# A change to a kernel

A Trainium2 kernel in Tile for eight cores. Each change is traced through the code before it is run; then its result is given, and at the end why.

## The inputs

From the reference program:

~~~python
kernel_name = 'mk_macaron_d1_jaxref_r8_2dbc9f'
~~~

The reference program's inputs, by name, type and shape, before any split over the cores:

~~~text
L0_attn_q: bfloat16 [2, 512, 512]
L0_attn_w_qkv: bfloat16 [6144, 512]
L0_attn_w_dense: bfloat16 [512, 4096]
L0_ffn_gate_w: bfloat16 [16, 512]
L0_ffn_w_gate_up: bfloat16 [16, 256, 512]
L0_ffn_w_down: bfloat16 [16, 512, 128]
L0_ffn_shared_w_gate_up: bfloat16 [1024, 512]
L0_ffn_shared_w_down: bfloat16 [512, 512]
~~~

## The kernel

This version passes the check below. Parts that the changes do not touch are left out, as marked.

~~~python
from concourse import mybir
import concourse.bass as bass
from concourse.masks import make_identity, make_causal_mask
BF = mybir.dt.bfloat16
F32 = mybir.dt.float32
AF = mybir.ActivationFunctionType
ALU = mybir.AluOpType
AX = mybir.AxisListType
EIGHT = ("core_a", "core_b", "hbm")
def input_shard_spec():
    return {
        "L0_attn_q": (None, EIGHT, None),
        "L0_attn_w_dense": (None, EIGHT),
        "L0_ffn_w_gate_up": (EIGHT, None, None),
        "L0_ffn_w_down": (EIGHT, None, None),
        "L0_ffn_shared_w_down": (None, EIGHT),
    }
class Op:
    __slots__ = (
        "costs", "fn", "reads", "writes", "uses", "new", "lat", "preds", "succs", "level", "start", "end", "eng", "idx",
        "group", "table", "where", "xfer", "slot_at",
    )
class Scheduler:
    LAT = {"PE": 0.24, "V": 0.13, "S": 0.16, "P": 0.15, "D": 2.0, "Q": 0.0}
    TABLE = 1.28
    PRE, POST = 0.4, 0.36
    def __init__(self, slots):
        self.ops = []
        self.slots = slots
        self.writer = {}
        self.tag_of = {}
        self.users = {}
        self.group = None
    def op(self, costs, fn, r=(), w=(), use=(), new=(), xfer=None, table=None):
        o = Op()
        o.costs, o.fn, o.reads, o.writes, o.new = costs, fn, list(r), list(w), list(new)
        o.uses = list(use) + [key for _, key in o.new]
        o.xfer, o.table, o.group = xfer, table, self.group
        o.lat = None if xfer is None else self.PRE + xfer + self.POST
        o.idx = len(self.ops)
        for tag, key in o.new:
            self.tag_of[key] = tag
        for key in o.uses:
            self.users.setdefault(key, []).append(o)
        o.preds = []
        for key in o.reads:
            o.preds += self.writer[key]
        for key in o.writes:
            self.writer.setdefault(key, []).append(o)
        for key in use:
            first = self.users[key][0]
            if first is not o:
                o.preds.append(first)
        o.preds = list({id(p): p for p in o.preds}.values())
        self.ops.append(o)
        return o
    def latency(self, o, eng, to):
        if o.lat is not None:
            return o.lat
        if eng == "PE" and to == "PE":
            return 0.0
        return self.LAT[eng]
# ... lines 63 to 76 left out
    def run(self, prio):
# ... lines 78 to 87 left out
        while ready:
# ... lines 89 to 128 left out
            for key in o.uses:
                slot_held[key][0] = max(slot_held[key][0], o.end)
                left[key] -= 1
                if left[key] == 0:
# ... lines 133 to 138 left out
        order.sort(key=lambda o: o.start)
        return order, max(o.end for o in order)
def c_pe(*cols):
    return {"PE": sum(max(c, 64) for c in cols) / 1950.0 + 0.003 * len(cols)}
def c_v(n):
    return n / 960.0 + 0.065
def c_v2(n):
    return n / 1920.0 + 0.065
def c_s(n):
    return n / 1200.0 + 0.055
SLOTS = {
    "sc": 3, "mm": 2, "tp": 2, "ex": 1,
    "sg": 3, "t1": 3, "act": 3, "p": 6, "pT": 3,
}
BIAS = {
    ("ffn0", 0): 45.1, ("ffn0", 1): -7.05, ("attn", 0): -9.31, ("attn", 1): -10.61, ("ffn1", 0): -10.46, ("ffn1", 1): -60,
}
class Kernel:
    def __init__(self, tc, ins, outs):
        self.tc, self.nc, self.ins, self.out = tc, tc.nc, ins, outs[0]
        self.S = Scheduler(SLOTS)
        self.T = {}
        self.n = 0
    def const(self, name, shape, dt):
        self.T[name] = self.cp.tile(shape, dt, name=name)
        return self.T[name]
    def take(self, tag, key, slot):
        shape, dt, pool = {
            "sc": ([128, 512], F32, self.ps),
            "mm": ([128, 512], F32, self.ps),
            "tp": ([128, 1024], BF, self.ps),
            "ex": ([128, 512], F32, self.ps),
            "sg": ([128, 512], F32, self.wk),
            "t1": ([128, 512], F32, self.wk),
            "act": ([128, 512], BF, self.wk),
            "p": ([128, 512], BF, self.wk),
            "pT": ([128, 4, 4, 128], BF, self.wk),
        }[tag]
        self.T[key] = pool.tile(shape, dt, name=f"{tag}{slot}", bufs=1)
    def op(self, costs, fn, r=(), w=(), use=(), new=(), xfer=None, table=None):
        def emit(o):
            for tag, key in new:
                if key not in self.T:
                    self.take(tag, key, o.where[key])
            fn(o.eng)
        return self.S.op(costs, emit, r, w, use, new, xfer, table)
    def copy(self, eng, out, in_):
        if eng == "V":
            self.nc.vector.tensor_copy(out, in_)
        elif eng == "P":
            self.nc.gpsimd.tensor_copy(out, in_)
        else:
            self.nc.scalar.copy(out, in_)
    def buffers(self):
        shapes = {}
# ... lines 194 to 204 left out
        for q in range(4):
            shapes["part", q] = [128, 512]
        self.X = {}
        for key, shape in shapes.items():
            self.X[key] = self.cp.tile(shape, BF, name="x_" + "_".join(map(str, key)))[:]
        self.weights = {key: self.X[key] for key in self.X if key[0] in ("c0", "c1")}
        for key, ap in self.weights.items():
            self.X[key] = ap[0:32]
        rows = self.cp.tile([128, 8, 512], BF, name="x_rows")
# ... lines 214 to 221 left out
        for r in range(3):
            for b in range(2):
                if r == 2:
                    self.sources[r, b] = self.sources[0, b]
                else:
                    self.sources[r, b] = self.cp.tile([128, 4, 512], BF, name=f"src{r}{b}")
        return list(self.X.values())
    def transfer(self, key):
        return {"c0": 0.18, "c1": 0.09, "part": 0.364, "rows": 0.364}.get(key[0], 1.456)
    def send(self, key, src, r, dst=None, **pattern):
        def fn(eng):
            buf = self.X[key]
            sem = self.cc.sems[self.slot[key]]
            inc = self.cc.remote_dma_broadcast_einops(dst(buf) if dst else buf, src(), remote_sem=sem, **pattern)
            self.cc.wait_inc(sem, inc, acquire=[buf])
        self.op({"P": 0.1}, fn, r=r, w=[("X", key)], xfer=self.transfer(key))
    def send_sum(self, r, b):
        src, dst = self.sources[r, b], self.X["rs", r, b]
        def ready(eng):
            signal = self.cc.sems[self.signal[r, b]]
            inst = self.cc.remote_sem_update_broadcast(signal, release_for_reading=[src[:]])
            self.cc.wait_inc(signal, inst.ins.remote_sem_inc(), block_collective=True, acquire=[])
            sem = self.cc.sems[self.slot["rs", r, b]]
            inc = self.cc.remote_dma_broadcast_einops(
                dst, src[:].rearrange("p t h -> p (t h)"), remote_sem=sem, reduce="R (S p) (q f) -> S (p q) f",
                sizes=dict(p=16, q=8), op=ALU.add,
            )
            self.cc.wait_inc(sem, inc, acquire=[dst], acquire_for_writing=[src[:]])
        self.op({"P": 0.6}, ready, r=[("src", r, b)], w=[("X", ("rs", r, b))], xfer=2.913)
    def load(self, key, fn, nbytes, r=()):
        self.op({"D": nbytes / 330e3 + 0.02}, lambda eng: fn(), r=r, w=[key])
    def loads(self):
        nc, ins = self.nc, self.ins
        T = self.T
# ... lines 256 to 259 left out
        wd = ins["L0_ffn_w_down"]
        dma = nc.sync.dma_start
        self.const("x", [128, 512], BF)
        self.const("g_n", [16, 512], BF)
        self.const("gu_n", [128, 4, 512], BF)
        self.const("sgu_n", [128, 512], BF)
        self.const("dn_n", [128, 2, 4, 128], BF)
        self.const("sd_n", [128, 4, 64], BF)
        self.const("xr", [128, 2, 256], BF)
        self.const("qkv_n", [128, 6, 512], BF)
        self.const("wd_n", [128, 4, 512], BF)
        self.load("x", lambda: dma(out=T["x"][:], in_=x.rearrange("b t h -> (b t) h")), 131072)
        for i in range(2):
# ... lines 273 to 284 left out
            lambda: dma(out=T["sd_n"][:], in_=ins["L0_ffn_shared_w_down"].rearrange("(j p) i -> p j i", p=128)),
            65536,
        )
        def shared(m):
            if m == 0:
                self.pid = nc.sync.partition_id()
            dma(out=T["sgu_n"][m * 64 : m * 64 + 64, :], in_=sgu[bass.ds(self.pid * 64 + 512 * m, 64), :])
        for m in range(2):
            self.load("sgu_n", lambda m=m: shared(m), 65536)
        self.load("xr", lambda: dma(out=T["xr"][:], in_=x.rearrange("b t (g f) -> (t g) b f", g=2)), 131072)
    def attention_loads(self):
        nc, ins, T = self.nc, self.ins, self.T
        wq = ins["L0_attn_w_qkv"]
        dma = nc.sync.dma_start
        def hold(eng):
            a = self.X["ag0", 0]
            nc.gpsimd.tensor_copy(T["qkv_n"][:, :, 0:1], a[:, 0, 0:6].unsqueeze(2))
            nc.gpsimd.tensor_copy(T["wd_n"][:, :, 0:1], a[:, 0, 0:4].unsqueeze(2))
        self.op({"P": 0.2}, hold, r=[("X", ("ag0", 0))], w=["hold"])
        for key, lo, n in (("k", 4096, 128), ("v", 5120, 128), ("q", 0, 512)):
            m = {"q": 0, "k": 4, "v": 5}[key]
            def fn(lo=lo, n=n, m=m):
                dma(
                    out=T["qkv_n"][:, m : m + n // 128, :],
                    in_=wq[bass.ds(self.pid * n + lo, n), :].rearrange("(n p) h -> p n h", p=128),
                )
            self.load((key, "w_n"), fn, n * 1024, r=["hold"])
        self.load(
            "wd_n",
            lambda: dma(out=T["wd_n"][:], in_=ins["L0_attn_w_dense"].rearrange("(j p) c -> p j c", p=128)),
            524288,
            r=["hold"],
        )
    def identity(self):
        nc, T = self.nc, self.T
        self.const("ident", [128, 128], BF)
        self.const("mhalf", [128, 1], F32)
        def ident(eng):
            make_identity(nc, T["ident"][:])
            nc.gpsimd.memset(T["mhalf"][:], -0.5)
        self.op({"P": 0.7}, ident, w=["ident", "mhalf"])
    def constants(self):
        nc, T = self.nc, self.T
        for name, shape, dt in (
            ("identh", [128, 128], BF), ("ones", [128, 128], BF), ("mask", [128, 128], BF), ("identf", [128, 128], F32),
            ("swapf", [128, 128], F32), ("evenf", [128, 64], F32), ("sel", [128, 2, 128], BF), ("id2", [32, 16], BF), ("zero", [128, 16], BF), ("blocks", [128, 16], BF),
        ):
            self.const(name, shape, dt)
        for b in range(2):
            self.const(f"act2{b}", [128, 512], BF)
        def fill(key, ap, value, n, r=("ag0_src",)):
            self.op({"P": n / 1150.0 + 0.03}, lambda eng: nc.gpsimd.memset(ap(), value), r=r, w=[key])
        self.op({"V": 0.14}, lambda eng: nc.vector.memset(T["ones"][:], 1.0), w=["ones"])
        fill("sel0", lambda: T["sel"][:], 0.0, 256)
        fill("zero", lambda: T["zero"][:], 0.0, 16)
        for b in range(2):
            fill(("act2", b), lambda b=b: T[f"act2{b}"][64:128, :], 0.0, 512)
        fill("sdT", lambda: T["sdT"][64:128, :], 0.0, 512)
        for key in (("c0", 0), ("c0", 1), ("c1", 0), ("c1", 1)):
            for lo, hi in ((32, 64), (64, 128)):
                w = self.weights["c0",][:, key[1], :] if key[0] == "c0" else self.weights[key]
                fill(("cz", key), lambda w=w, lo=lo, hi=hi: w[lo:hi, :], 0.0, 512)
        self.op(
            {"P": 0.4}, lambda eng: make_causal_mask(nc, T["mask"][:], mask_val=-1e30), r=["ag0_src"], w=["mask"]
        )
        def vec_consts(eng):
            nc.vector.tensor_scalar(T["identh"][:], T["ident"][:], 0.5, None, op0=ALU.mult)
            nc.vector.tensor_copy(T["identf"][:], T["ident"][:])
            pairs = lambda key: T[key][:].rearrange("p (w g) -> p w g", g=2)
            for g in range(2):
                nc.vector.tensor_copy(pairs("swapf")[:, :, g], pairs("ident")[:, :, 1 - g])
            nc.vector.tensor_copy(T["evenf"][:], pairs("ident")[:, :, 0])
            nc.vector.tensor_reduce(
                T["blocks"][:], T["identh"][:].rearrange("k (r p) -> k p r", p=16), axis=AX.X, op=ALU.max
            )
            nc.vector.tensor_add(T["id2"][:], T["ident"][0:32, 0:16], T["ident"][0:32, 16:32])
        self.op({"V": 1.2}, vec_consts, r=["ident", "ag0_src"], w=["vconst"])
        def sel(eng):
            vpid = nc.vector.partition_id()
            for e in range(2):
                nc.vector.tensor_copy(
                    T["sel"][0:32, e, :], T["id2"][:, bass.ds(vpid * 2 + e, 1)].to_broadcast([32, 128])
                )
        self.op({"V": 0.6}, sel, r=["vconst", "sel0"], w=["sel"])
    def keep_warm(self, order):
        nc, T = self.nc, self.T
        pe = [o for o in order if o.eng == "PE"]
        fillers = []
        last = 0.0
        for i, o in enumerate(pe):
            gap = o.start - last
            if gap > 0.25 and last > 3.0:
                for q in pe[i:]:
                    if q.new and q.slot_at <= last:
                        break
                else:
                    q = None
                n = int((gap - 0.1) / 0.07)
                if q is not None:
                    fillers.append((last, q, n))
            last = o.end
        def fill(q, n):
            tag, key = q.new[0]
            if key not in T:
                self.take(tag, key, q.where[key])
            bank = T[key][:].bitcast(F32) if tag == "tp" else T[key][:]
            for _ in range(n):
                nc.tensor.matmul(bank[:, 0:128], lhsT=T["ident"][:], rhs=T["ident"][:], start=True, stop=True)
        todo = [(o.start, 1, lambda o=o: o.fn(o)) for o in order]
        todo += [(t, 0, lambda q=q, n=n: fill(q, n)) for t, q, n in fillers]
        todo.sort(key=lambda x: x[:2])
        for _, _, fn in todo:
            fn()
    def transposes(self, key, r, blocks, out, cols, cost_scale=1.0):
        nc, T = self.nc, self.T
        tp = ("tp", key)
        def pe(eng):
            t = T[tp]
            for i, blk in enumerate(blocks()):
                n, m = blk.shape[0], blk.shape[1]
                nc.tensor.transpose(t[0:m, i * 128 : i * 128 + n], blk, T["ident"][0:n, 0:n])
        self.op(c_pe(*[128] * cols), pe, r=list(r) + ["ident"], w=[tp], new=[("tp", tp)])
        self.op(
            {"V": c_v2(128 * cols), "S": c_s(128 * cols)},
            lambda eng: self.copy(eng, *out(T[tp])),
            r=[tp],
            w=[key],
            use=[tp],
        )
    def ffn_tiles(self):
        for name, shape in (
            ("guT", [128, 4, 512]), ("sguT", [128, 4, 128]), ("dnT", [128, 2, 512]), ("sdT", [128, 512]), ("gT", [128, 4, 16]),
        ):
            self.const(name, shape, BF)
    def ffn_weights(self):
        T = self.T
        def rows(dst, src_key, src, m, key):
            self.transposes(
                key,
                [src_key] + ([] if key == ("guT", 0) else ["first"]),
                lambda: [src()[:, kk * 128 : kk * 128 + 128] for kk in range(4)],
                lambda t: (T[dst][:, :, m * 128 : m * 128 + 128], t[:, 0:512].rearrange("p (k c) -> p k c", k=4)),
                4,
            )
        self.rows = rows
        for m in range(4):
            rows("guT", ("gu_n", m // 2), lambda m=m: T["gu_n"][:, m, :], m, ("guT", m))
        rows("sguT", "sgu_n", lambda: T["sgu_n"][:], 0, "sguT")
        for e in range(2):
# ... lines 434 to 447 left out
    def attention_weights(self):
        T = self.T
        self.const("qkvT", [128, 4, 768], BF)
        self.const("wdT", [128, 4, 512], BF)
        for m in (4, 0, 5, 1, 2, 3):
            src = {4: "k", 5: "v"}.get(m, "q")
            self.rows("qkvT", (src, "w_n"), lambda m=m: T["qkv_n"][:, m, :], m, ("qkvT", m))
        for h in range(4):
            self.transposes(
# ... lines 457 to 462 left out
    def first_norm(self):
        nc, T = self.nc, self.T
# ... lines 465 to 467 left out
        ):
            self.const(name, shape, dt)
        def stats(eng):
            nc.vector.bn_stats(T["st0"][:], T["x"][:])
            nc.vector.bn_aggr(T["mv0"][:], T["st0"][:])
            nc.vector.tensor_scalar(T["ve0"][:], T["mv0"][:, 1:2], 1e-5, None, op0=ALU.add)
# ... lines 474 to 487 left out
        )
        tp = ("tp", "first")
        def turn(eng):
            for kk in range(4):
                nc.tensor.transpose(
                    T[tp][:].bitcast(BF)[:, kk * 128 : kk * 128 + 128], T["xn0"][:, kk * 128 : kk * 128 + 128], T["ident"][:]
                )
        self.op({"PE": 0.43}, turn, r=["n0", "ident"], w=[tp, "first"], new=[("mm", tp)])
        for b in range(2):
            self.op(
                {"VS"[b]: (c_v2 if b == 0 else c_s)(256)},
                lambda eng, b=b: self.copy(
                    eng, T["ag0_src"][:, b, :, :],
                    T[tp][:].bitcast(BF)[:, 0:512].rearrange("p (k b t) -> p b k t", k=4, b=2)[:, b, :, :],
                ),
                r=[tp], w=["ag0_src", ("ag0_src", b)], use=[tp],
            )
        for b in range(2):
            self.send(("ag0", b), lambda b=b: T["ag0_src"][:, b, :, :], [("ag0_src", b)], repeat="R p c t -> S p c (R t)")
    def first_route(self):
        nc, T = self.nc, self.T
# ... lines 509 to 523 left out
        def pe(eng):
            lg = T[ex]
            for kk in range(4):
                nc.tensor.matmul(lg[:, 0:16], lhsT=T["xT"][:, kk, :], rhs=T["gT"][:, kk, :], start=kk == 0, stop=kk == 3)
            for kk in range(4):
                nc.tensor.matmul(lg[:, 16:32], lhsT=T["ones"][:], rhs=T["gT"][:, kk, :], start=kk == 0, stop=kk == 3)
        self.op(c_pe(*[64] * 8), pe, r=["xT", "gT", "ones"], w=["lg0"], new=[("ex", ex)])
        for name, shape in (("gsum", [128, 16]), ("l0", [128, 16])):
            self.const(name, shape, F32)
        def logits(eng):
            nc.vector.tensor_copy(T["gsum"][:], T[ex][:, 16:32])
            self.logits("l0", 128, T[ex][:, 0:16], T["mv0"][:, 0:1], T["rstd0"][:])
# ... lines 536 to 540 left out
    def logits(self, dst, n, raw, mean, rstd):
        nc, T = self.nc, self.T
        out = T[dst][0:n, :]
        nc.vector.scalar_tensor_tensor(
            out=out, in0=T["gsum"][0:n, :], scalar=mean, in1=raw, op0=ALU.mult, op1=ALU.subtract, reverse1=True
        )
        nc.vector.tensor_scalar(out, out, rstd, None, op0=ALU.mult)
    def route(self, name, ex, logits, r, n):
        nc, T = self.nc, self.T
# ... lines 550 to 552 left out
        ):
            self.const(nm + name, shape, dt)
        t = lambda nm: T[nm + name]
        def top(eng):
            nc.vector.max(t("m8")[0:n, :], logits())
            nc.vector.tensor_scalar(
                t("nmid")[0:n, :], t("m8")[0:n, 0:1], t("m8")[0:n, 1:2], -0.5, op0=ALU.add, op1=ALU.mult
            )
            nc.vector.tensor_scalar(t("msk")[0:n, :], logits(), t("m8")[0:n, 1:2], 0.5, op0=ALU.is_ge, op1=ALU.mult)
# ... lines 562 to 565 left out
            r=[("top", name)],
            w=[("th", name)],
            use=[ex],
            table=("exp", "silu"),
        )
        def weights(eng):
            nc.vector.scalar_tensor_tensor(
                out=t("cw")[0:n, :], in0=t("th")[0:n, :], scalar=1.0, in1=t("msk")[0:n, :], op0=ALU.add, op1=ALU.mult
            )
            nc.vector.tensor_copy(t("cc")[0:n, 0:16], t("cw")[0:n, :])
            nc.vector.tensor_sub(t("cc")[0:n, 16:32], t("cw")[0:n, :], t("cc")[0:n, 0:16])
        self.op({"V": 0.55}, weights, r=[("th", name)], w=[("cc", name)])
        region = lambda: T[ex][0:32, 128:192].bitcast(BF)[:, 0:n]
        self.op(
            c_pe(128),
            lambda eng: nc.tensor.transpose(region(), t("cc")[0:n, :], T["ident"][0:n, 0:n]),
            r=[("cc", name)],
            w=[("ccT", name)],
            use=[ex],
        )
        self.op(
            {"V": 0.13},
            lambda eng: nc.vector.tensor_copy(t("cT")[:, 0:n], region()),
            r=[("ccT", name)],
            w=[("cT", name)],
            use=[ex],
        )
    def by_tile(self, s, b, out, *ins):
        if (s, b) != (1, 1):
            return (out, *ins)
        return (
            out.rearrange("i (q s p) -> i s q p", q=4, s=8),
            *[x.rearrange("i (s q p) -> i s q p", s=8, q=4) for x in ins],
        )
    def ffn(self, s, b):
        nc, T, X = self.nc, self.T, self.X
        if s == 0:
            xkey, ckey = ("X", ("ag0", b)), ("X", ("c0",))
            xk = lambda kk: X["ag0", b][:, kk, :]
            cT = lambda: self.weights["c0",][:, b, :]
        else:
            xkey, ckey = ("X", ("ag", 1, b)), ("X", ("c1", b))
            xk = lambda kk: X["ag", 1, b][:, kk, :]
            cT = lambda: self.weights["c1", b]
        ckeys = [ckey, ("cz", ("c0" if s == 0 else "c1", b))]
        for e in (0, 1, 2):
            g, u, sg, t1, a, cb = [(nm, s, b, e) for nm in ("g", "u", "sg", "t1", "act", "cb")]
            def proj(eng, key, wt, lo):
                for kk in range(4):
                    nc.tensor.matmul(T[key][:], lhsT=T[wt][:, kk, lo : lo + 128], rhs=xk(kk), start=kk == 0, stop=kk == 3)
            if e < 2:
                self.op(
                    c_pe(*[512] * 4), lambda eng, g=g, e=e: proj(eng, g, "guT", e * 256), r=[xkey, ("guT", 2 * e)], w=[g],
                    new=[("sc", g)],
                )
                self.op(
                    c_pe(*[512] * 4), lambda eng, u=u, e=e: proj(eng, u, "guT", e * 256 + 128), r=[xkey, ("guT", 2 * e + 1), g],
                    w=[u], new=[("sc", u)],
                )
                self.op(
                    c_pe(512),
                    lambda eng, cb=cb, e=e: nc.tensor.matmul(
                        T[cb][:].bitcast(F32), lhsT=T["sel"][:, e, :], rhs=cT(), start=True, stop=True
                    ),
                    r=ckeys + ["sel", u], w=[cb], new=[("tp", cb)],
                )
                self.op(
                    {"S": c_s(512)}, lambda eng, g=g, sg=sg: nc.scalar.activation(T[sg][:], T[g][:], AF.Silu), r=[g], w=[sg],
                    use=[g], new=[("sg", sg)], table=("silu",),
                )
                self.op(
                    {"V": c_v(512)}, lambda eng, u=u, sg=sg, t1=t1: nc.vector.tensor_mul(T[t1][:], T[u][:], T[sg][:]),
                    r=[u, sg], w=[t1], use=[u, sg], new=[("t1", t1)],
                )
                self.op(
                    {"V": c_v(512)},
                    lambda eng, a=a, t1=t1, cb=cb: nc.vector.tensor_mul(*self.by_tile(s, b, T[a][:], T[cb][:].bitcast(F32), T[t1][:])),
                    r=[t1, cb], w=[a], use=[t1, cb], new=[("act", a)],
                )
            else:
                self.op(
                    c_pe(*[512] * 4), lambda eng, g=g: proj(eng, g, "sguT", 0), r=[xkey, "sguT"], w=[g], new=[("sc", g)]
                )
                self.op(
                    {"S": c_s(512)},
                    lambda eng, g=g, sg=sg: nc.scalar.activation(T[sg][0:64, :], T[g][0:64, :], AF.Silu),
                    r=[g], w=[sg], use=[g], new=[("sg", sg)], table=("silu",),
                )
                self.op(
                    {"V": c_v(512)},
                    lambda eng, g=g, sg=sg: nc.vector.tensor_mul(
                        *self.by_tile(s, b, T[f"act2{b}"][0:64, :], T[g][64:128, :], T[sg][0:64, :])
                    ),
                    r=[sg, ("act2", b)] + ([("ffn_done", 0, b)] if s else []), w=[a], use=[g, sg],
                )
        acts = [("act", s, b, e) for e in range(3)]
        def down(eng, o, t):
            ws = (T["dnT"][:, 0, :], T["dnT"][:, 1, :], T["sdT"][:])
            av = (T[acts[0]], T[acts[1]], T[f"act2{b}"])
            for i in (2, 0, 1):
                cols = slice(t * 128, t * 128 + 128) if (s, b) == (1, 1) else slice(t, None, 4)
                nc.tensor.matmul(T[o][:], lhsT=av[i][:, cols], rhs=ws[i], start=i == 2, stop=i == 1)
        self.project_out(0 if s == 0 else 2, b, down, 3, acts + [("dnT", 0), ("dnT", 1), "sdT"], acts[:2])
        self.S.writer.setdefault(("ffn_done", s, b), []).extend(self.S.writer[("src", 0 if s == 0 else 2, b)])
    def project_out(self, r, b, mm, n, reads, use):
        nc, T = self.nc, self.T
        src = self.sources[r, b]
        for t in range(4):
            o = ("o", r, b, t)
            self.op(c_pe(*[512] * n), lambda eng, o=o, t=t: mm(eng, o, t), r=reads, w=[o], use=use, new=[("mm", o)])
            self.op(
                {"V": c_v(512), "S": c_s(512)},
                lambda eng, o=o, t=t: self.copy(eng, src[:, t, :], T[o][:]),
                r=[o], w=[("src", r, b)], use=[o],
            )
            if (r, b) == (2, 1):
                self.send(
                    ("part", t), lambda t=t: src[:, t, :], [("src", r, b)], rearrange="R (S p) f -> S (R p) f",
                    sizes=dict(p=16),
                )
        if (r, b) != (2, 1):
            self.send_sum(r, b)
    def output(self, b):
        nc, T, X = self.nc, self.T, self.X
        if b == 0:
            y = self.const("y", [128, 256], BF)
            self.op(
                {"V": 0.34},
                lambda eng: nc.vector.scalar_tensor_tensor(
                    out=y[:], in0=X["rs", 2, 0], scalar=0.5, in1=T["xs_1_0"][:], op0=ALU.mult, op1=ALU.add
                ),
                r=[("X", ("rs", 2, 0)), ("acc", 1, 0)], w=["y"],
            )
            self.send(("ag", 2, 0), lambda: y[:], ["y"], repeat="R p f -> S p R f")
            rows = self.out[0].rearrange("(r t) (g f) -> (t g) r f", r=8, g=2)
            self.op({"D": 1.56}, lambda eng: nc.sync.dma_start(out=rows, in_=X["ag", 2, 0]), r=[("X", ("ag", 2, 0))])
            return
        for q in range(4):
            acc = ("yq", q)
            y = self.const(f"y{q}", [16, 512], BF)
            def residual(eng, q=q, acc=acc):
                out = T[acc][0:16, :]
                nc.tensor.matmul(out, lhsT=T["zero"][:], rhs=T["guT"][:, 0, :], start=True, stop=False)
                for g in range(2):
                    pick = T["ident"][:, q * 32 + g : q * 32 + 32 : 2]
                    for part in ("xhi_1_1", "xlo_1_1"):
                        nc.tensor.matmul(out[:, g * 256 : g * 256 + 256], lhsT=pick, rhs=T[part][:], start=False, stop=False)
            self.op(
                c_pe(512, *[256] * 4), residual, r=[("xhi", 1, 1), ("xlo", 1, 1), "zero", ("src", 2, 1)], w=[("yr", q)],
                new=[("sc", acc)],
            )
            self.op(
                c_pe(512),
                lambda eng, q=q, acc=acc: nc.tensor.matmul(
                    T[acc][0:16, :], lhsT=T["blocks"][:], rhs=X["part", q], start=False, stop=True
                ),
                r=[("yr", q), ("X", ("part", q)), "vconst"], w=[acc], use=[acc],
            )
            for eng, lo in (("V", 0), ("S", 256)):
                self.op(
                    {eng: c_v(256)},
                    lambda eng, acc=acc, y=y, lo=lo: self.copy(eng, y[:, lo : lo + 256], T[acc][0:16, lo : lo + 256]),
                    r=[acc], w=[("y", q)], use=[acc],
                )
            self.send(("rows", q), lambda y=y: y[:], [("y", q)], repeat="R p f -> S p R f")
            rows = self.out[1].rearrange("(r q p) f -> q p r f", r=8, q=4)[q]
            self.op(
                {"D": 0.4}, lambda eng, q=q, rows=rows: nc.sync.dma_start(out=rows, in_=X["rows", q]),
                r=[("X", ("rows", q))],
            )
    def after(self, r, b):
        nc, T, X = self.nc, self.T, self.X
        ex = ("ex", r, b)
        n = f"_{r}_{b}"
        acc = lambda: T["xs" + n][:]
        self.const("xs" + n, [128, 256], F32)
        def begin(eng):
            old = T["xr"][:, b, :] if r == 0 else T[f"xs_{r - 1}_{b}"][:]
            nc.vector.scalar_tensor_tensor(
                out=acc(), in0=X["rs", r, b], scalar=0.5 if r == 0 else 1.0, in1=old, op0=ALU.mult, op1=ALU.add
            )
        self.op(
            {"V": 0.34}, begin, r=[("X", ("rs", r, b)), "xr" if r == 0 else ("acc", r - 1, b)], w=[("acc", r, b)],
        )
        for nm, shape, dt in (
            ("st", [128, 6], F32), ("st2", [128, 2, 6], F32), ("mv", [128, 2], F32), ("ve", [128, 1], F32),
            ("xn", [128, 256], BF), ("hi", [128, 4, 64], BF), ("xhi", [128, 256], BF), ("xlo", [128, 256], BF),
        ):
            self.const(nm + n, shape, dt)
        t = lambda nm: T[nm + n]
        self.op({"V": 0.42}, lambda eng: nc.vector.bn_stats(t("st")[:], acc()), r=[("acc", r, b)], w=[("st", r, b)])
        def swap(eng):
            nc.tensor.matmul(T[ex][:, 256:262], lhsT=T["identf"][:], rhs=t("st")[:], start=True, stop=True)
            nc.tensor.matmul(T[ex][:, 262:268], lhsT=T["swapf"][:], rhs=t("st")[:], start=True, stop=True)
        self.op({"PE": 0.06}, swap, r=[("st", r, b), "vconst"], w=[("pr", r, b)], new=[("ex", ex)])
        def var(eng):
            nc.vector.bn_aggr(t("mv")[:], T[ex][:, 256:268])
            nc.vector.tensor_scalar(t("ve")[:], t("mv")[:, 1:2], 1e-5, None, op0=ALU.add)
        self.op({"V": 0.33}, var, r=[("pr", r, b)], w=[("ve", r, b)], use=[ex])
        self.op(
            {"P": 0.5},
            lambda eng: nc.gpsimd.tensor_tensor(out=t("mv")[:, 1:2], in0=t("ve")[:], in1=T["mhalf"][:], op=ALU.pow),
            r=[("ve", r, b), "mhalf"], w=[("rstd", r, b)],
        )
        self.op(
            {"V": 0.36},
            lambda eng: nc.vector.tensor_scalar(
                t("xn")[:], acc(), t("mv")[:, 0:1], t("mv")[:, 1:2], op0=ALU.subtract, op1=ALU.mult
            ),
            r=[("rstd", r, b)], w=[("xn", r, b)],
        )
        region = lambda: T[ex][:, 384:512].bitcast(BF)
        def turn(eng):
            for c in range(2):
                nc.tensor.transpose(
                    region()[:, c * 128 : c * 128 + 128], t("xn")[:, c * 128 : c * 128 + 128], T["ident"][:]
                )
        self.op(c_pe(128, 128), turn, r=[("xn", r, b)], w=[("t", r, b)], use=[ex])
        by_row = lambda ap: ap.rearrange("p (c w g) -> p g c w", c=2, g=2)
        by_col = lambda ap: ap.rearrange("p (g c) w -> p g c w", g=2)
        self.op(
            {"V": 0.27}, lambda eng: nc.vector.tensor_copy(by_col(t("hi")[:]), by_row(region())), r=[("t", r, b)],
# ... lines 788 to 792 left out
        self.op(
            {"S": c_s(256), "V": c_v(256), "P": 0.35}, lambda eng: self.copy(eng, t("xhi")[:], acc()), r=[("acc", r, b)],
            w=[("xhi", r, b)],
        )
        self.op(
            {"V": c_v(256)}, lambda eng: nc.vector.tensor_sub(t("xlo")[:], acc(), t("xhi")[:]), r=[("xhi", r, b)],
            w=[("xlo", r, b), ("res", r, b)],
        )
        if r == 1:
            self.second_route(b, ex, by_row, by_col)
    def second_route(self, b, ex, by_row, by_col):
        nc, T = self.nc, self.T
        n = f"_1_{b}"
        t = lambda nm: T[nm + n]
        tp = ("tp", "res", b)
        for nm, shape, dt in (("xp", [128, 2, 4, 64], BF), ("l", [64, 16], F32)):
            self.const(nm + n, shape, dt)
        def turn(eng):
            for x, nm in enumerate(("xhi", "xlo")):
                for c in range(2):
                    lo = x * 256 + c * 128
                    nc.tensor.transpose(T[tp][:, lo : lo + 128], t(nm)[:, c * 128 : c * 128 + 128], T["ident"][:])
        self.op(c_pe(*[128] * 4), turn, r=[("xhi", 1, b), ("xlo", 1, b)], w=[tp], new=[("tp", tp)])
        for x in range(2):
            self.op(
                {"V": c_v2(256), "S": c_s(256)},
                lambda eng, x=x: self.copy(
                    eng, by_col(t("xp")[:, x, :, :]), by_row(T[tp][:, x * 256 : x * 256 + 256])
                ),
                r=[tp], w=[("xp", b)], use=[tp],
            )
        def pe(eng):
            for i in range(8):
                nc.tensor.matmul(
                    T[ex][0:64, 272:288], lhsT=t("xp")[:, i // 4, i % 4, :], rhs=T["gT"][:, i % 4, :], start=i == 0, stop=i == 7
                )
        self.op({"PE": 0.5}, pe, r=[("xp", b), "gT"], w=[("lg", b)], use=[ex])
        self.op(
            {"PE": 0.05},
            lambda eng: nc.tensor.matmul(
                T[ex][0:64, 288:290], lhsT=T["evenf"][:], rhs=t("mv")[:], start=True, stop=True
            ),
            r=[("rstd", 1, b)], w=[("mv64", b)], use=[ex],
# ... lines 836 to 843 left out
    def attention(self, b):
        nc, T, X = self.nc, self.T, self.X
        xkey = ("X", ("ag", 0, b))
        xa = lambda: X["ag", 0, b]
        for nm, shape in (("qkT", [128, 5, 512]), ("v", [128, 4, 128]), ("attnT", [128, 4, 512])):
            self.const(f"{nm}{b}", shape, BF)
        for nm in ("nmax", "ssum", "rsum"):
            self.const(f"{nm}{b}", [128, 4, 4, 1], F32)
        qkT, v, attnT, nmax, ssum, rsum = [T[f"{nm}{b}"] for nm in ("qkT", "v", "attnT", "nmax", "ssum", "rsum")]
        for m in (4, 0, 1, 5, 2, 3):
            o = ("qkv", b, m)
            if m == 5:
                def pe(eng, o=o):
                    for t in range(4):
                        for kk in range(4):
                            nc.tensor.matmul(
                                T[o][:, t * 128 : t * 128 + 128], lhsT=xa()[:, kk, t * 128 : t * 128 + 128],
                                rhs=T["qkvT"][:, kk, 640:768], start=kk == 0, stop=kk == 3,
                            )
                self.op(c_pe(*[128] * 16), pe, r=[xkey, ("qkvT", m)], w=[o], new=[("mm", o)])
                out = lambda: v[:].rearrange("p t d -> p (t d)")
            else:
                def pe(eng, o=o, m=m):
                    for kk in range(4):
                        nc.tensor.matmul(
                            T[o][:], lhsT=T["qkvT"][:, kk, m * 128 : m * 128 + 128], rhs=xa()[:, kk, :], start=kk == 0,
                            stop=kk == 3,
                        )
                self.op(c_pe(*[512] * 4), pe, r=[xkey, ("qkvT", m)], w=[o], new=[("mm", o)])
                out = lambda m=m: qkT[:, m, :]
            if m < 4:
                def scaled(eng, o=o, out=out):
                    if eng == "S":
                        nc.scalar.mul(out(), T[o][:], 128.0**-0.5)
                    else:
                        nc.vector.tensor_scalar(out(), T[o][:], 128.0**-0.5, None, op0=ALU.mult)
                self.op({"V": c_v(512), "S": c_s(512)}, scaled, r=[o], w=[("qkvo", b, m)], use=[o])
            else:
                self.op(
                    {"V": c_v(512), "S": c_s(512)}, lambda eng, o=o, out=out: self.copy(eng, out(), T[o][:]), r=[o],
                    w=[("qkvo", b, m)], use=[o],
                )
        for st in range(4):
            pT = ("pT", b, st)
            w = (st + 1) * 128
            per = 512 // w if st < 2 else 1
            for h0 in range(0, 4, per):
                heads = list(range(h0, h0 + per))
                sc, p = ("s", b, st, h0), ("p", b, st, h0)
                def scores(eng, sc=sc, heads=heads, st=st, w=w):
                    for i, h in enumerate(heads):
                        nc.tensor.matmul(
                            T[sc][:, i * w : i * w + w], lhsT=qkT[:, h, st * 128 : st * 128 + 128], rhs=qkT[:, 4, 0:w],
                            start=True, stop=False,
                        )
                        nc.tensor.matmul(
                            T[sc][:, i * w + w - 128 : i * w + w], lhsT=T["ident"][:], rhs=T["mask"][:], start=False, stop=True
                        )
                self.op(
                    c_pe(*[w, 128] * per), scores, r=[("qkvo", b, 4), "mask"] + [("qkvo", b, h) for h in heads], w=[sc],
                    new=[("sc", sc)],
                )
                view = lambda key, w=w, per=per: T[key][:, 0 : per * w].rearrange("p (h w) -> p h w", h=per)
                self.op(
                    {"V": c_v(per * w)},
                    lambda eng, sc=sc, view=view, st=st, h0=h0, per=per: nc.vector.tensor_reduce(
                        nmax[:, st, h0 : h0 + per, 0], view(sc), axis=AX.X, op=ALU.max, negate=True
                    ),
                    r=[sc], w=[("max",) + sc], use=[sc],
                )
                def exps(eng, sc=sc, p=p, st=st, h0=h0, w=w, i=0):
                    nc.scalar.activation(
                        T[p][:, i * w : i * w + w], T[sc][:, i * w : i * w + w], AF.Exp, bias=nmax[:, st, h0 + i, :],
                        accum_out=ssum[:, st, h0 + i, :],
                    )
                for i in range(per):
                    self.op(
                        {"S": c_s(w) + 0.1}, lambda eng, i=i, exps=exps: exps(eng, i=i), r=[("max",) + sc], w=[("e",) + sc],
                        use=[sc] + ([p] if i else []), new=[("p", p)] if i == 0 else [], table=("exp",),
                    )
                self.op(
# ... lines 925 to 927 left out
                    ),
                    r=[("e",) + sc], w=[("rs",) + sc],
                )
                def scale(eng, p=p, view=view, st=st, h0=h0, per=per, w=w):
                    e = nc.gpsimd if eng == "P" else nc.vector
                    e.tensor_mul(view(p), view(p), rsum[:, st, h0 : h0 + per, :].to_broadcast([128, per, w]))
                self.op(
                    {"P": per * w * 0.00215 + 0.08, "V": c_v(per * w)}, scale, r=[("rs",) + sc], w=[("pn",) + sc], use=[p]
                )
            for h0, nh in [(0, 4)] if st < 2 else [(0, 2), (2, 2)]:
                tp = ("tp", b, st, h0)
                groups = [(h - h % per, h % per) for h in range(h0, h0 + nh)]
                blk = st + 1
                def turn(eng, tp=tp, groups=groups, st=st, w=w, blk=blk):
                    for i, (g, j) in enumerate(groups):
                        p = T["p", b, st, g]
                        for t in range(blk):
                            c = (i * blk + t) * 128
                            nc.tensor.transpose(
                                T[tp][:, c : c + 128], p[:, j * w + t * 128 : j * w + t * 128 + 128], T["ident"][:]
                            )
# ... lines 949 to 952 left out
                )
                def back(eng, tp=tp, pT=pT, h0=h0, nh=nh, blk=blk):
                    self.copy(
                        eng,
                        T[pT][:, 0:blk, h0 : h0 + nh, :].rearrange("p t h s -> p h t s"),
                        T[tp][:, 0 : nh * blk * 128].rearrange("p (h t s) -> p h t s", h=nh, t=blk),
                    )
# ... lines 960 to 964 left out
            def pv(eng, o=o, pT=pT, blk=blk):
                for t in range(blk):
                    nc.tensor.matmul(
                        T[o][:], lhsT=v[:, t, :], rhs=T[pT][:, t, :, :].rearrange("p h s -> p (h s)"), start=t == 0,
                        stop=t == blk - 1,
                    )
# ... lines 971 to 978 left out
        def dense(eng, o, t):
            for h in range(4):
                nc.tensor.matmul(T[o][:], lhsT=attnT[:, h, t::4], rhs=T["wdT"][:, h, :], start=h == 0, stop=h == 3)
# ... lines 982 to 1021 left out
~~~

## The check

Each version is built for the chip and then run in the instruction-level simulator with its race detector on. The run must end, and the outputs must be finite and agree with the reference within bounds. A version can fail by a data race, a semaphore race, a deadlock, NaN or inf, wrong values, a read of memory that it has not written, or a refusal by the build. The simulator fills memory that was never written with NaN and refuses most reads of bytes that still belong to an earlier tile. Tile gives a tile its slot at its first write; tiles of one tag take their slots in the order in which the code first writes them, while other ready work may be reordered; a deadlock over slots is found when the kernel is built. The race detector takes semaphore waits and drains, with what follows from them, as order. Queue order serves between TensorE's matmuls and transposes, except in the row-tile case below; on another engine it does not order a compute instruction's write after an earlier compute instruction's read, whatever the distance. It also counts as data races, when nothing orders them, two engines on one PSUM bank and 32-partition quadrant, reads included; two matmuls from different row tiles of one tiling mode into one bank and quadrant; and two Pool instructions in which different Q7 cores both read or both write the same 16 partitions, the cores being counted from each operand's start partition. A wait on an engine's compute instruction covers its earlier compute instructions. Most reads of SBUF or PSUM bytes last written under another tensor's name are refused, padding included.

## Change 1, to the kernel above

~~~diff
--- before.py
+++ after.py
@@ -327,7 +327,7 @@
         nc, T = self.nc, self.T
         for name, shape, dt in (
             ("identh", [128, 128], BF), ("ones", [128, 128], BF), ("mask", [128, 128], BF), ("identf", [128, 128], F32),
-            ("swapf", [128, 128], F32), ("evenf", [128, 64], F32), ("sel", [128, 2, 128], BF), ("id2", [32, 16], BF), ("zero", [128, 16], BF), ("blocks", [128, 16], BF),
+            ("swapf", [128, 128], F32), ("evenf", [128, 64], F32), ("sel", [128, 2, 128], BF), ("id2", [32, 16], BF), ("blocks", [128, 16], BF),
         ):
             self.const(name, shape, dt)
         for b in range(2):
@@ -336,7 +336,6 @@
             self.op({"P": n / 1150.0 + 0.03}, lambda eng: nc.gpsimd.memset(ap(), value), r=r, w=[key])
         self.op({"V": 0.14}, lambda eng: nc.vector.memset(T["ones"][:], 1.0), w=["ones"])
         fill("sel0", lambda: T["sel"][:], 0.0, 256)
-        fill("zero", lambda: T["zero"][:], 0.0, 16)
         for b in range(2):
             fill(("act2", b), lambda b=b: T[f"act2{b}"][64:128, :], 0.0, 512)
         fill("sdT", lambda: T["sdT"][64:128, :], 0.0, 512)
@@ -608,7 +607,7 @@
             xk = lambda kk: X["ag", 1, b][:, kk, :]
             cT = lambda: self.weights["c1", b]
         ckeys = [ckey, ("cz", ("c0" if s == 0 else "c1", b))]
-        for e in (0, 1, 2):
+        for e in (2, 0, 1) if s else (0, 1, 2):
             g, u, sg, t1, a, cb = [(nm, s, b, e) for nm in ("g", "u", "sg", "t1", "act", "cb")]
             def proj(eng, key, wt, lo):
                 for kk in range(4):
@@ -627,20 +626,25 @@
                     lambda eng, cb=cb, e=e: nc.tensor.matmul(
                         T[cb][:].bitcast(F32), lhsT=T["sel"][:, e, :], rhs=cT(), start=True, stop=True
                     ),
-                    r=ckeys + ["sel", u], w=[cb], new=[("tp", cb)],
+                    r=ckeys + ["sel", g if b else u], w=[cb], new=[("tp", cb)],
                 )
                 self.op(
                     {"S": c_s(512)}, lambda eng, g=g, sg=sg: nc.scalar.activation(T[sg][:], T[g][:], AF.Silu), r=[g], w=[sg],
                     use=[g], new=[("sg", sg)], table=("silu",),
                 )
-                self.op(
-                    {"V": c_v(512)}, lambda eng, u=u, sg=sg, t1=t1: nc.vector.tensor_mul(T[t1][:], T[u][:], T[sg][:]),
-                    r=[u, sg], w=[t1], use=[u, sg], new=[("t1", t1)],
-                )
+                mid, end = (cb, u) if b else (u, cb)
+                bank = lambda key: T[key][:].bitcast(F32)
                 self.op(
                     {"V": c_v(512)},
-                    lambda eng, a=a, t1=t1, cb=cb: nc.vector.tensor_mul(*self.by_tile(s, b, T[a][:], T[cb][:].bitcast(F32), T[t1][:])),
-                    r=[t1, cb], w=[a], use=[t1, cb], new=[("act", a)],
+                    lambda eng, mid=mid, sg=sg, t1=t1: nc.vector.tensor_mul(T[t1][:], bank(mid), T[sg][:]),
+                    r=[mid, sg], w=[t1], use=[mid, sg], new=[("t1", t1)],
+                )
+                self.op(
+                    {"V": c_v(512)},
+                    lambda eng, a=a, t1=t1, end=end: nc.vector.tensor_mul(
+                        *self.by_tile(s, b, T[a][:], bank(end), T[t1][:])
+                    ),
+                    r=[t1, end], w=[a], use=[t1, end], new=[("act", a)],
                 )
             else:
                 self.op(
@@ -700,33 +704,29 @@
             rows = self.out[0].rearrange("(r t) (g f) -> (t g) r f", r=8, g=2)
             self.op({"D": 1.56}, lambda eng: nc.sync.dma_start(out=rows, in_=X["ag", 2, 0]), r=[("X", ("ag", 2, 0))])
             return
+        old = self.const("old", [16, 4, 512], F32)
+        def by_rows(eng):
+            for q in range(4):
+                nc.sync.dma_start(
+                    out=old[:, q, :].rearrange("p (g f) -> p g f", g=2),
+                    in_=T["xs_1_1"][q * 32 : q * 32 + 32, :].rearrange("(p g) f -> p g f", g=2),
+                )
+        self.op({"D": 0.5}, by_rows, r=[("acc", 1, 1)], w=["old"])
         for q in range(4):
             acc = ("yq", q)
             y = self.const(f"y{q}", [16, 512], BF)
-            def residual(eng, q=q, acc=acc):
-                out = T[acc][0:16, :]
-                nc.tensor.matmul(out, lhsT=T["zero"][:], rhs=T["guT"][:, 0, :], start=True, stop=False)
-                for g in range(2):
-                    pick = T["ident"][:, q * 32 + g : q * 32 + 32 : 2]
-                    for part in ("xhi_1_1", "xlo_1_1"):
-                        nc.tensor.matmul(out[:, g * 256 : g * 256 + 256], lhsT=pick, rhs=T[part][:], start=False, stop=False)
-            self.op(
-                c_pe(512, *[256] * 4), residual, r=[("xhi", 1, 1), ("xlo", 1, 1), "zero", ("src", 2, 1)], w=[("yr", q)],
-                new=[("sc", acc)],
-            )
             self.op(
                 c_pe(512),
                 lambda eng, q=q, acc=acc: nc.tensor.matmul(
-                    T[acc][0:16, :], lhsT=T["blocks"][:], rhs=X["part", q], start=False, stop=True
+                    T[acc][0:16, :], lhsT=T["blocks"][:], rhs=X["part", q], start=True, stop=True
                 ),
-                r=[("yr", q), ("X", ("part", q)), "vconst"], w=[acc], use=[acc],
-            )
-            for eng, lo in (("V", 0), ("S", 256)):
-                self.op(
-                    {eng: c_v(256)},
-                    lambda eng, acc=acc, y=y, lo=lo: self.copy(eng, y[:, lo : lo + 256], T[acc][0:16, lo : lo + 256]),
-                    r=[acc], w=[("y", q)], use=[acc],
-                )
+                r=[("X", ("part", q)), "vconst"], w=[acc], new=[("sc", acc)],
+            )
+            self.op(
+                {"V": c_v(512)},
+                lambda eng, q=q, acc=acc, y=y: nc.vector.tensor_add(y[:], T[acc][0:16, :], old[:, q, :]),
+                r=[acc, "old"], w=[("y", q)], use=[acc],
+            )
             self.send(("rows", q), lambda y=y: y[:], [("y", q)], repeat="R p f -> S p R f")
             rows = self.out[1].rearrange("(r q p) f -> q p r f", r=8, q=4)[q]
             self.op(
~~~

### Trace

1. Hunks in order.
- `constants`: tile `zero` [128,16] BF and its Pool fill are removed.
- `ffn`, loop: for s=1 the order becomes (2,0,1).
- `ffn`, `cb`: its order key is `g` for b=1, still `u` for b=0.
- `ffn`, products: `mid, end` is (cb,u) for b=1 and (u,cb) for b=0. Tags `sc`, `tp`, `t1`, `act` keep their shapes.
- `output(1)`: new tile `old` [16,4,512] F32, 8192 bytes per partition, filled by four sync DMAs from `xs_1_1`.
- `output(1)`: `residual` and the V/S copies go. One matmul with `start=True` into an `sc` bank and one VectorE add into `y{q}` remain.

2. Is `zero` still used? Its only printed reader was `residual`, which is deleted, along with the "zero" key in its `r` list. Lines are left out in several methods, and no use there is assumed.

3. Does the order (2,0,1) break a key? `op` looks up `self.writer[key]` for every read. The e=2 branch reads xkey, "sguT", ("act2",b) and ("ffn_done",0,b). None is written by e=0 or e=1 of the same call, and `ffn_done` is extended at the end of ffn(0,b). After the loop, `acts` is built from e in range(3), so `down` finds all three. Its matmuls still run i = 2,0,1, with start on 2 and stop on 1. The shared act2 is overwritten only after `ffn_done`, whose writers are the copies of the earlier `down` outputs. Tile also tracks the write after read on the tile itself.

4. Products, b=1, e=0. `cb` reads g, written by the op two above. t1 = bank(cb)·sg, then act = bank(u)·t1. `T[cb]` is [128,1024] BF, so its bitcast is [128,512] F32. `T[u]` is already F32 [128,512], and its bitcast leaves that shape. Each multiply has one PSUM operand and one SBUF operand, so the limit of one PSUM tensor input on VectorE holds.
- Late binding: `mid`, `sg`, `t1`, `a` and `end` are lambda defaults, and `bank` captures only T. The values at emission are those of their own e.
- Slot uses: `use=[mid, sg]` and `use=[t1, end]` cover cb and u once each, so both are released. g is released by Silu.
- by_tile for (1,1): `out` is split "(q s p) -> s q p" and the inputs "(s q p) -> s q p". The second product still carries the permutation and t1 is in plain order, as before.

5. Could slots lock up? An sc holder u for b=1 now waits for cb's product, and cb needs a `tp` slot. cb's other reads are the coefficient send, the `cz` fills, `sel` and g. None of these waits on u or on the product. With sc=3, g and u occupy two, and g is freed by Silu. With tp=2, cb is freed by the first product. No cycle appears in the printed dependencies. The scheduler's allocation lines are left out.

6. Output matmul, q=0..3. `blocks` [128,16] and `X["part", q]` [128,512] give [16,512] F32, one 2 KiB bank. The zero matmul that opened the group is gone, so `start=True` now sits on the only matmul; it clears the quadrant's bits and overwrites. `keep_warm` may first write columns 0:128 of this same tile with its own start. Both are TensorE writes in program order, and the later start overwrites columns 0:512 on 16 partitions. Only `T[acc][0:16, :]` is read.

7. Value check. The old form summed xhi + xlo + the blocks product with 0.5 entries. The new one adds `old`, meant to equal xs_1_1, in fp32. xlo came from xs − xhi, so the new sum is at least as precise. Row map: the old `pick` chose partition q*32+g+2i for row i, column half g. The new source "(p g) f" chooses partition q*32+2p+g into old[p,q,g*256+f]. For q=3, p=15, g=1 this is partition 96+31=127, the last one. The mapping agrees.

8. Is the DMA source legal? The view is [2 rows,16],[1 row,2],[1,256]. The Trainium skill's DMA engine page warns that an SBUF-side pattern whose non-leading dim steps whole partitions mis-addresses: later steps run inside the partition's row. Taken literally, g=1 would read 1024 bytes past xs_1_1's row, in another tensor's bytes. The example there, "(k p) f -> p k f", swaps the order of the partition factors. Here the order is unchanged: 2 rows equals 2 × 1 row, so the first two dims are exactly [1 row,32], and the elements form the plain block of 32 partitions × 256. Whether the lowering folds them is not printed, so this suspicion stays partly open.

9. Readiness of `old`. `by_rows` reads ("acc",1,1), written by `begin`, which fills all [128,256] of xs_1_1 before it is read. Four DMAs fill old[:,0..3,:] on all 16 partitions. The add reads "old", and Tile places the semaphore waits. DMA cannot touch PSUM, and neither side is PSUM. Nothing printed rewrites xs_1_1 afterwards.

10. The add: in0 is PSUM [16,512] F32, in1 SBUF [16,512] F32, output BF [16,512], all starting at partition 0. It writes all of `y{q}`, so the send has one producer instead of two. No second engine now reads that bank.

11. Space: 8192 bytes added and 32 removed per partition. Hidden tiles prevent an exact sum; the printed ones leave more than 8 KiB of room by a rough count.

12. Weighing: keys, slots, products, group flags and values close. The riskiest new access is the SBUF source of `by_rows`. It rests on `"(p g) f -> p g f"` keeping partition order, so that it names one contiguous run of 32 rows. If it is not folded, a read of another tile's bytes would come first. The forecast is a pass, with that reservation.

Verdict before the run: it passes the check (chance of passing: 62 in 100).

### Result

The version read memory that it had not written, or went out of bounds.

~~~text
concourse.bass_interp.WorkerFailure: Worker process crashed during simulation: 1 (exit code 1), 2 (exit code 1), 3 (exit code 1), 5 (exit code 1), 6 (exit code 1), 7 (exit code 1), 8 (exit code 1)
Worker 1 raised ValueError: xs_1_1_226: access pattern [[512, 16], [1, 512]] at element offset 0, with 4-byte elements, spans bytes [0, 2048) of each partition, counted from the tensor's first byte there, but the tensor's bytes there are [0, 1024). On trn2 a run past the end does not wrap into the next partition: it lands on whatever is allocated after the tensor in the same one. Keep the access inside the tensor, or allocate one tensor that covers the whole range
(The other workers' errors are in this exception's `raised`, and on stderr.)
~~~

## Trying a fix

Step 8 suspected this. In `by_rows` the rows of `xs_1_1` are 256 elements, 1024 bytes: [512, 16] is the partition step, and g and f merged into [1, 512], 2048 bytes. Each DMA must take one g, leaving every partition step in dim 0; the row map stays.

~~~diff
--- before.py
+++ after.py
@@ -708,8 +708,9 @@
         def by_rows(eng):
             for q in range(4):
-                nc.sync.dma_start(
-                    out=old[:, q, :].rearrange("p (g f) -> p g f", g=2),
-                    in_=T["xs_1_1"][q * 32 : q * 32 + 32, :].rearrange("(p g) f -> p g f", g=2),
-                )
+                for g in range(2):
+                    nc.sync.dma_start(
+                        out=old[:, q, g * 256 : g * 256 + 256],
+                        in_=T["xs_1_1"][q * 32 : q * 32 + 32, :].rearrange("(p g) f -> p g f", g=2)[:, g, :],
+                    )
         self.op({"D": 0.5}, by_rows, r=[("acc", 1, 1)], w=["old"])
         for q in range(4):
~~~

Each source becomes [512, 16] and [1, 256] from offset (q*32+g)*256, so it spans 1024 bytes of each of 16 partitions and ends at partition 127 for q=3, g=1. Eight DMAs fill all of `old`; its space is unchanged. The message already reads a first step of 512 as partitions, so the two-row step should be accepted. The main risk is a later fault in the reordered products or output group that this one hid. Chance of passing: 87 in 100.

The patched version passed the check.

The pass confirms that one g per DMA keeps the reads inside `xs_1_1` and that the reordered products and output group hold in the check; the patched version was not run on a chip. The patch cures the access and gives up only the count, eight DMAs for four. "Each DMA must take one g" is too strong: the deleted `pick` matmuls, another place to mend, also move odd rows correctly.

## Why change 1 failed

In an SBUF-side DMA source, only dim 0 selects partitions; the rule is on the Trainium skill's DMA page, which has such patterns measured on trn2: they build and run, but read whatever is allocated after the tensor in the same partition. A chip would then put wrong residuals in the second batch's output; this kernel was not run there. Before the change, `pick` chose the rows of this residual through a matmul, and no DMA read `xs_1_1` for it.

The trace in hindsight. Step 8 found the place and cited the right rule, then left it "partly open". It assumed that the 2-row and 1-row dims might fold into `[1 row,32]`. The strides put the g step flush against the inner run, and the message's `[[512, 16], [1, 512]]` shows that the adjacent pair that merged is g with f. Unfolded, the 1-row step in a non-leading dim breaks the same rule, so without that fold, which nothing printed supports, the source was not safe either.

Step 7 checked the mapping by flat row numbers, partition 96+31=127, which the hardware does not follow; for q=3, p=15 the leading dim starts at partition 126 and g=1 stays there. In the patched version g=1 starts its own pattern one partition later, so the flat row map holds. For the source, step 9 checked when `xs_1_1` is written, not which of its bytes are read. Step 12 then forecast a pass although the cited warning decided the case.

To carry over. When a change gives a DMA an SBUF source or destination split as "(p g) f -> p g f", write out its [step, count] pairs: any dim after the first that steps a whole row stays in the same partition and overruns the tensor, even when the flat row order looks unchanged. The exception is a destination walked through a DGE shape register, which may step partitions in later dims.
